# A change to a kernel

A Trainium2 kernel in raw Bass. Each change is traced through the code before it is run; then its result is given, and at the end why.

## The inputs

From the reference program:

~~~python
kernel_name = 'mk_seq_postln_d1_jaxref_r4_1a34f2'
~~~

The reference program's inputs, by name, type and shape:

~~~text
L0_attn_x: float32 [4, 1024, 256]
L0_attn_Wq: float32 [256, 256]
L0_attn_Wk: float32 [256, 256]
L0_attn_Wv: float32 [256, 256]
L0_attn_Wo: float32 [256, 256]
L0_ffn_ln_w: float32 [256]
L0_ffn_ln_b: float32 [256]
L0_ffn_router_w: float32 [256, 8]
L0_ffn_gate_w: float32 [8, 256, 512]
L0_ffn_up_w: float32 [8, 256, 512]
L0_ffn_down_w: float32 [8, 512, 256]
L0_ffn_sh_gate: float32 [256, 512]
L0_ffn_sh_up: float32 [256, 512]
L0_ffn_sh_down: float32 [512, 256]
~~~

## The kernel

This version passes the check below. Parts that the changes do not touch are left out, as marked.

~~~python
# ... lines 1 to 4 stand in the diff
F32 = mybir.dt.float32
BF16 = mybir.dt.bfloat16
I32 = mybir.dt.int32
ALU = mybir.AluOpType
ACT = mybir.ActivationFunctionType
X = mybir.AxisListType.X
P = 128
BATCH, SEQ, D = 4, 1024, 256
HEADS = 16
DK = D // HEADS
TOKENS = BATCH * SEQ
DC = D // P
BLOCK = 512
BT = BLOCK // P
BLOCKS = TOKENS // BLOCK
TILES = TOKENS // P
SEQ_TILES = SEQ // P
GROUP = 4
GROUPS = HEADS // GROUP
UNITS = BATCH * GROUPS
GD = GROUP * DK
THETA = 10000.0
EPS = 1e-5
NEG = -3.0e38
PARTS = 3
K_PART = [0, 0, 1, 1, 0, 2]
Q_PART = [0, 1, 0, 1, 2, 0]
ROWS = DK * len(K_PART)
ROWS_MAX = ROWS + PARTS
EXPERTS = 8
INNER = 512
IC = INNER // P
REGION = TOKENS + P
SLOTS = TILES + EXPERTS
def wait(eng, semaphore, value):
    if not isinstance(value, int) or value > 0:
        eng.wait_ge(semaphore, value)
def stand(eng, marker):
    eng.sem_inc(marker, 1)
class Bufs:
    def __init__(self, nc, ctx):
        self.nc, self.ctx = nc, ctx
    def sb(self, name, shape, dtype=F32):
        return self.ctx.enter_context(self.nc.sbuf_tensor(name, shape, dtype))
    def ps(self, name, shape, dtype=F32):
        return self.ctx.enter_context(self.nc.psum_tensor(name, shape, dtype))
    def sem(self, name):
        return self.ctx.enter_context(self.nc.semaphore(name))
def project(nc, io, keep, scratch):
    ident = keep["ident"]
    v_all = keep["v_all"]
    ROPE_TILES = 2 * DC
    with ExitStack() as ctx:
        b = Bufs(nc, ctx)
        w_raw = b.sb("w_raw", [P, 4, DC, D])
        w_t = b.sb("w_t", [P, 3, DC, D])
        cos = b.sb("cos_sb", [P, SEQ])
        sin = b.sb("sin_sb", [P, SEQ])
        x_in = b.sb("x_in", [P, 2, BT, D])
        x_t = b.sb("x_t", [P, 2, DC, BLOCK])
        raw = b.sb("raw", [P, 2, BLOCK])
        swapped = b.sb("swapped", [P, 2, BLOCK])
        cosed = b.sb("cosed", [P, 2, BLOCK])
        rot = b.sb("rot", [P, 2, BLOCK])
        rest = b.sb("rest", [P, 2, BLOCK])
        parts = b.sb("parts", [P, ROPE_TILES, PARTS, BLOCK], BF16)
        turn_ps = b.ps("turn_ps", [P, DC, BLOCK])
        qk_ps = b.ps("qk_ps", [P, ROPE_TILES, BLOCK])
        v_ps = b.ps("v_ps", [P, BT, D])
        w_in = b.sem("w_in")
        tables_in = b.sem("tables_in")
        x_loaded = [b.sem("x_loaded0"), b.sem("x_loaded1")]
        ident_half, ident_made = b.sem("ident_half"), b.sem("ident_made")
        w_turned, w_kept = b.sem("w_turned"), b.sem("w_kept")
        x_turned = b.sem("x_turned")
        xt_first, xt_second = b.sem("xt_first"), b.sem("xt_second")
        qk_done, v_done = b.sem("qk_done"), b.sem("v_done")
        v_kept = b.sem("v_kept")
        raw_ready, cos_ready = b.sem("raw_ready"), b.sem("cos_ready")
        swap_ready, sin_ready, rot_ready = b.sem("swap_ready"), b.sem("sin_ready"), b.sem("rot_ready")
# ... lines 85 to 91 left out
        def _(sp):
# ... lines 93 to 99 left out
            def store(i, odd, batch):
                for q in range(ROPE_TILES):
                    wait(sp, low_ready, ROPE_TILES * i + q + 1)
                    which, chunk = q // DC, q % DC
                    for g in range(P // GD):
                        unit = batch * GROUPS + chunk * (P // GD) + g
                        dst = scratch["qk"][which][unit]
                        sp.dma_start(dst[:, :, bass.ds(odd * BLOCK, BLOCK)].rearrange("s r t -> r s t"),
# ... lines 108 to 122 left out
        def _(pe):
# ... lines 124 to 143 left out
            def project_qk(i, odd):
                pe.wait_ge(xt_first, i + 1)
                pe.wait_ge(xt_second, i + 1)
                for q in range(ROPE_TILES):
                    which, o = q // DC, q % DC
                    wait(pe, raw_ready, ROPE_TILES * (i - 1) + q + 1)
                    for c in range(DC):
                        last = nc.tensor.matmul(qk_ps[:, q], w_t[:, which, c, o * P:(o + 1) * P],
# ... lines 152 to 175 left out
        def _(act):
# ... lines 177 to 187 left out
            def rope(i, odd, batch):
                for s in range(ROPE_TILES + 2):
# ... lines 190 to 199 left out
                    if s >= 2:
                        q = s - 2
                        act.wait_ge(rest_ready, ROPE_TILES * i + q + 1)
                        nc.scalar.copy(parts[:, q, 1], rest[:, q % 2]).then_inc(mid_ready, 1)
# ... lines 204 to 222 left out
        def _(dve):
# ... lines 224 to 228 left out
            def rope(i, odd):
                for s in range(ROPE_TILES + 2):
                    if s < ROPE_TILES:
# ... lines 232 to 234 left out
                        stand(dve, dve_stood)
                        nc.vector.stream_shuffle(swapped[:, s % 2], raw[:, s % 2], swap).then_inc(swap_ready, 1)
                        dve.wait_ge(swap_ready, k + 1)
                        nc.vector.tensor_tensor(swapped[:, s % 2], swapped[:, s % 2],
                                                sin[:, odd * BLOCK:(odd + 1) * BLOCK],
                                                ALU.mult).then_inc(sin_ready, 1)
                    if s >= 2:
                        q = s - 2
                        dve.wait_ge(mid_ready, ROPE_TILES * i + q + 1)
                        nc.vector.tensor_tensor(parts[:, q, 2], rest[:, q % 2], parts[:, q, 1],
                                                ALU.subtract).then_inc(low_ready, 1)
                    if s < ROPE_TILES:
                        dve.wait_ge(cos_ready, k + 1)
                        dve.wait_ge(sin_ready, k + 1)
                        wait(dve, rest_ready, k - 1)
                        nc.vector.tensor_tensor(rot[:, s % 2], cosed[:, s % 2], swapped[:, s % 2],
                                                ALU.add).then_inc(rot_ready, 1)
            dve.wait_ge(tables_in, 32)
            copy_xt(0, 0)
            def step(batch):
                rope(2 * batch, 0)
                copy_xt(2 * batch + 1, 1)
                rope(2 * batch + 1, 1)
                if not (isinstance(batch, int) and batch == BATCH - 1):
                    copy_xt(2 * batch + 2, 0)
            step(0)
            with dve.Fori(1, BATCH - 1) as batch:
                step(batch)
            step(BATCH - 1)
        @block.gpsimd
        def _(pool):
            nc.gpsimd.memset(ident[:], 0.0).then_inc(ident_half, 1)
            pool.wait_ge(ident_half, 1)
            nc.gpsimd.affine_select(out=ident[:], in_=ident[:], compare_op=ALU.not_equal, fill=1.0, base=0,
                                    pattern=[[-1, P]], channel_multiplier=1).then_inc(ident_made, 1)
            pool.wait_ge(tables_in, 32)
            def step(batch):
                for odd in range(2):
                    i = 2 * batch + odd
                    for s in range(ROPE_TILES + 1):
                        if s < ROPE_TILES:
                            k = ROPE_TILES * i + s
                            pool.wait_ge(raw_ready, k + 1)
                            wait(pool, rot_ready, k - 1)
                            nc.gpsimd.tensor_tensor(cosed[:, s % 2], raw[:, s % 2],
                                                    cos[:, odd * BLOCK:(odd + 1) * BLOCK],
                                                    ALU.mult).then_inc(cos_ready, 1)
                        if s >= 1:
                            q = s - 1
                            k = ROPE_TILES * i + q
                            pool.wait_ge(high_ready, k + 1)
                            wait(pool, low_ready, k - 1)
                            nc.gpsimd.tensor_tensor(rest[:, q % 2], rot[:, q % 2], parts[:, q, 0],
                                                    ALU.subtract).then_inc(rest_ready, 1)
            step(0)
            with pool.Fori(1, BATCH - 1) as batch:
                step(batch)
            step(BATCH - 1)
def rope_tables():
    dim = np.arange(0, DK, 2, dtype=np.float32)
    inv_freq = (np.float32(1.0) / np.power(np.float32(THETA), dim / np.float32(DK))).astype(np.float32)
    angle = np.arange(SEQ, dtype=np.float32)[None, :] * np.repeat(inv_freq, 2)[:, None]
    sign = np.where(np.arange(DK) % 2 == 0, -1.0, 1.0).astype(np.float32)[:, None]
    return np.tile(np.cos(angle), (P // DK, 1)), np.tile(np.sin(angle) * sign, (P // DK, 1))
class Unit:
    RING = 3
    def __init__(self, i, slot, turn):
        self.i, self.slot, self.turn = i, slot, turn
    def ahead(self, k):
        return Unit(self.i + k, (self.slot + k) % self.RING, self.turn + (self.slot + k) // self.RING)
    def exists(self):
        return not isinstance(self.i, int) or self.i < UNITS
    @staticmethod
    def number(i):
        return Unit(i, i % Unit.RING, i // Unit.RING)
def each_unit(eng, step):
    for i in range(2):
        step(Unit.number(i))
    with eng.Fori(0, (UNITS - 4) // Unit.RING) as turn:
        for k in range(2, 2 + Unit.RING):
# ... lines 315 to 320 stand in the diff
    pieces = []
    for t in range(SEQ_TILES):
        for chunk in range(t // BT + 1):
# ... lines 324 to 337 stand in the diff
    with ExitStack() as ctx:
        b = Bufs(nc, ctx)
        k_stack = b.sb("k_stack", [P, RING, GROUP, SEQ], BF16)
        q_stack = b.sb("q_stack", [P, RING, GROUP, SEQ], BF16)
        probs = b.sb("probs", [P, RING, GROUP, BLOCK])
        v_ones = b.sb("v_ones", [P, RING, SEQ_TILES, GROUP, 2 * DK])
        maxima = b.sb("maxima", [P, RING, 2, GROUP, SEQ_TILES])
        neg_max = b.sb("neg_max", [GROUP * SEQ_TILES, P])
        neg_rest = b.sb("neg_rest", [GROUP * SEQ_TILES, P])
        neg_parts = b.sb("neg_parts", [GROUP * SEQ_TILES, PARTS, P], BF16)
        out_t = b.sb("out_t", [P, 2, BLOCK])
        recip = b.sb("recip", [P, 2, BT, GROUP])
        heads_out = b.sb("heads_out", [P, 2, BT, GROUP, DK])
        ident_bf = b.sb("ident_bf", [P, P], BF16)
        mask = b.sb("mask", [P, P], BF16)
        scores_ps = b.ps("scores_ps", [P, 2, 2, BLOCK])
        max_ps = b.ps("max_ps", [P, 2, BLOCK])
        out_ps = b.ps("out_ps", [P, BLOCK])
        turn_ps = b.ps("turn_ps2", [P, BT, P])
        loaded = [b.sem(f"stacks_loaded{r}") for r in range(RING)]
        neg_loaded = b.sem("neg_loaded")
        consts_half, consts_made, k_ones = b.sem("consts_half"), b.sem("consts_made"), b.sem("k_ones")
        piece_done, piece_reduced = b.sem("piece_done"), b.sem("piece_reduced")
        combined, max_turned = b.sem("combined"), b.sem("max_turned")
        neg_copied, neg_split = b.sem("neg_copied"), b.sem("neg_split")
        v_grouped = b.sem("v_grouped")
        scores_done, exp_done, masked = b.sem("scores_done"), b.sem("exp_done"), b.sem("masked")
        pv_done, out_copied = b.sem("pv_done"), b.sem("out_copied")
        out_turned, recip_done, normed = b.sem("out_turned"), b.sem("recip_done"), b.sem("normed")
        heads_stored = [b.sem("heads_stored0"), b.sem("heads_stored1")]
        pool_stood = b.sem("pool_stood")
        block = ctx.enter_context(nc.Block())
        @block.sync
        def _(sp):
            def load(u):
                if not u.exists():
                    return
                wait(sp, scores_done, 2 * STEPS * (u.i - 2))
                for stack, part, src in ((k_stack, K_PART, scratch["qk"][1]), (q_stack, Q_PART, scratch["qk"][0])):
                    for e, n in enumerate(part):
                        sp.dma_start(stack[e * DK:(e + 1) * DK, u.slot],
                                     src[u.i, n].rearrange("(h d) t -> d h t", d=DK)).then_inc(loaded[u.slot], 16)
            def send_neg(u):
                if not u.exists():
                    return
                sp.wait_ge(neg_split, 4 * (u.i + 1))
                for n in range(PARTS):
                    dst = q_stack[ROWS + n:ROWS + n + 1, u.slot]
                    sp.dma_start(dst.rearrange("o h (t c) -> o (h t) c", c=P),
                                 neg_parts[:, n]).then_inc(neg_loaded, 16)
            def store_heads(u, c):
                if isinstance(u.i, int) and u.i < 0:
                    return
                sp.wait_ge(normed, 2 * u.i + c + 1)
                sp.dma_start(scratch["heads"][u.i, c],
                             heads_out[:, c].rearrange("p t h d -> p (t h d)")).then_inc(heads_stored[c], 16)
            def step(u):
                load(u.ahead(2))
                store_heads(u.ahead(-1), 1)
                store_heads(u, 0)
                send_neg(u.ahead(1))
            load(Unit.number(0))
            load(Unit.number(1))
            send_neg(Unit.number(0))
            each_unit(sp, step)
            store_heads(Unit.number(UNITS - 1), 1)
            for c in range(2):
# ... lines 405 to 414 stand in the diff
                    wait(pe, piece_reduced, PIECES * u.i + n - 1)
                    for k in range(heads):
                        bank = max_ps[:, n % 2, k * keys:(k + 1) * keys]
                        diagonal = chunk == t // BT
                        last = nc.tensor.matmul(bank, q_stack[:ROWS, u.slot, h0 + k, t * P:(t + 1) * P],
                                                k_stack[:ROWS, u.slot, h0 + k, chunk * BLOCK:chunk * BLOCK + keys],
                                                start=True, stop=not diagonal)
                        if diagonal:
                            last = nc.tensor.matmul(bank[:, keys - P:], ident_bf[:], mask[:],
                                                    start=False, stop=True)
                    last.then_inc(piece_done, 1)
            def turn_max(u):
                if not u.exists():
                    return
                pe.wait_ge(combined, u.i + 1)
                wait(pe, normed, 2 * u.i - 1)
# ... lines 431 to 466 stand in the diff
                pe.wait_ge(out_copied, 2 * u.i + c + 1)
                wait(pe, normed, 2 * u.i + c)
                if c == 1:
                    wait_neg = u.ahead(1)
                    if wait_neg.exists():
                        pe.wait_ge(neg_copied, wait_neg.i + 1)
                for t in range(BT):
# ... lines 474 to 502 stand in the diff
            def exp(u, s):
                c, mt, n0 = steps[s]
                wait(act, pv_done, STEPS * u.i + s - 2)
                for pair in range(2):
                    act.wait_ge(scores_done, 2 * (STEPS * u.i + s) + pair + 1)
                    nc.scalar.activation(probs[:, s % RING, 2 * pair:2 * pair + 2, n0:],
                                         scores_ps[:, pair, :, n0:], ACT.Exp).then_inc(exp_done, 1)
            def copy_out(u, c):
                if isinstance(u.i, int) and u.i < 0:
                    return
                act.wait_ge(pv_done, STEPS * u.i + (BT if c == 0 else STEPS))
                wait(act, out_turned, 2 * u.i + c - 1)
                nc.scalar.copy(out_t[:, c], out_ps[:]).then_inc(out_copied, 1)
            def negate(u):
                if not u.exists():
                    return
                act.wait_ge(max_turned, u.i + 1)
                wait(act, neg_split, 4 * u.i)
                nc.scalar.mul(neg_max[:], turn_ps[:GROUP * SEQ_TILES, 0], -1.0).then_inc(neg_copied, 1)
            def load_weights(u):
                if isinstance(u.i, int) or u.slot == 1:
                    return
                name, turn = ("gate", u.turn) if u.slot == 2 else ("up", u.turn - 1)
                for k in range(PER_TURN):
                    e = PER_TURN * turn + k
                    act.dma_start(keep[name][:, bass.ds(e, 1)], io[f"{name}_w"][bass.ds(e, 1)].rearrange(
                        "e (c p) n -> p e c n", p=P)).then_inc(keep["weights_in"], 16)
            def step(u):
                for s in range(STEPS):
                    if s == 1:
                        copy_out(u.ahead(-1), 1)
                    if s == 5:
                        copy_out(u, 0)
                    if s == 8:
                        load_weights(u)
                    if s == 9:
                        negate(u.ahead(1))
                    exp(u, s)
            negate(Unit.number(0))
            each_unit(act, step)
# ... lines 543 to 552 stand in the diff
                    dve.wait_ge(piece_done, PIECES * u.i + n + 1)
                    nc.vector.tensor_reduce(maxima[:, u.slot, chunk, h0:h0 + heads, t],
                                            max_ps[:, n % 2, :heads * keys].rearrange("p (h k) -> p h k", h=heads),
                                            X, ALU.max).then_inc(piece_reduced, 1)
            def combine(u):
                if not u.exists():
                    return
                dve.wait_ge(piece_reduced, PIECES * (u.i + 1))
                both = maxima[:, u.slot, :, :, BT:]
                nc.vector.tensor_tensor(both[:, 0], both[:, 0], both[:, 1], ALU.max).then_inc(combined, 1)
            def normalise(u, c):
                if isinstance(u.i, int) and u.i < 0:
                    return
                k = 2 * u.i + c
                dve.wait_ge(out_turned, k + 1)
                wait(dve, heads_stored[c], 16 * u.i)
                rows = turn_ps[:].rearrange("p t (h e) -> p t h e", h=GROUP)
                nc.vector.reciprocal(recip[:, c], rows[:, :, :, DK]).then_inc(recip_done, 1)
                dve.wait_ge(recip_done, k + 1)
                nc.vector.tensor_tensor(heads_out[:, c], rows[:, :, :, :DK],
# ... lines 573 to 606 stand in the diff
                wait(pool, pv_done, STEPS * (u.i - 2))
                stand(pool, pool_stood)
                nc.gpsimd.tensor_copy(v_ones[:, u.slot, :, :, :DK],
                                      v_all[:, u.i].rearrange("p t (h d) -> p t h d", h=GROUP)).then_inc(v_grouped, 1)
            def split_neg(u):
                if not u.exists():
                    return
                n = 4 * u.i
                pool.wait_ge(neg_copied, u.i + 1)
                wait(pool, neg_loaded, 16 * PARTS * u.i)
                stand(pool, pool_stood)
                nc.gpsimd.tensor_copy(neg_parts[:, 0], neg_max[:]).then_inc(neg_split, 1)
                pool.wait_ge(neg_split, n + 1)
                nc.gpsimd.tensor_tensor(neg_rest[:], neg_max[:], neg_parts[:, 0], ALU.subtract).then_inc(neg_split, 1)
                pool.wait_ge(neg_split, n + 2)
                stand(pool, pool_stood)
                nc.gpsimd.tensor_copy(neg_parts[:, 1], neg_rest[:]).then_inc(neg_split, 1)
                pool.wait_ge(neg_split, n + 3)
                nc.gpsimd.tensor_tensor(neg_parts[:, 2], neg_rest[:], neg_parts[:, 1], ALU.subtract).then_inc(neg_split, 1)
            def drop_later_keys(u, s):
                c, mt, n0 = steps[s]
                pool.wait_ge(exp_done, 2 * (STEPS * u.i + s) + 2)
                stand(pool, pool_stood)
                tile = probs[:, s % RING, :, n0:n0 + P]
                nc.gpsimd.affine_select(out=tile, in_=tile, compare_op=ALU.is_ge, fill=0.0, base=0,
                                        pattern=[[0, GROUP], [1, P]], channel_multiplier=-1).then_inc(masked, 1)
            def step(u):
                for s in range(STEPS):
                    if s in DIAGONAL:
                        drop_later_keys(u, s)
                    if s == 8:
# ... lines 638 to 644 stand in the diff
def by_batch(eng, step):
    step(0)
    with eng.Fori(1, BATCH - 1) as batch:
        step(batch)
    step(BATCH - 1)
def mix(nc, io, keep, scratch):
    ident, wo_t, acc = keep["ident"], keep["wo_t"], keep["acc"]
    chosen_all, rank_all, counts = keep["chosen_all"], keep["rank_all"], keep["counts"]
    with ExitStack() as ctx:
        b = Bufs(nc, ctx)
        sh_gate = b.sb("sh_gate_sb", [P, DC, INNER])
        sh_up = b.sb("sh_up_sb", [P, DC, INNER])
        sh_down = b.sb("sh_down_sb", [P, IC, D])
        router = b.sb("router_sb", [P, DC, EXPERTS])
        ln_w = b.sb("ln_w_sb", [P, D])
        ln_b = b.sb("ln_b_sb", [P, D])
        res = b.sb("res", [P, 2, BT, D])
        heads = b.sb("heads_in", [P, 2, BT, GROUPS, GD])
        heads_t = b.sb("heads_t", [P, DC, BLOCK])
        x1 = b.sb("x1", [P, 2, BT, D])
        xf = b.sb("xf", [P, BT, D])
        xf_t = b.sb("xf_t", [P, 2, DC, BLOCK])
        row = b.sb("row", [P, BT, D])
        silu = b.sb("silu", [P, 2, INNER])
        hidden = b.sb("hidden", [P, 2, INNER])
        hidden_t = b.sb("hidden_t", [P, 2, INNER])
        stats = b.sb("stats", [P, BT, 6])
        moments = b.sb("moments", [P, BT, 2])
        var_eps = b.sb("var_eps", [P, BT])
        rstd = b.sb("rstd", [P, BT])
        minus_half = b.sb("minus_half", [P, BT])
        top = b.sb("top", [P, BT])
        score = b.sb("score", [P, 2, BT])
        is_top = b.sb("is_top", [P, BT, EXPERTS])
        candidate = b.sb("candidate", [P, BT, EXPERTS])
        number = b.sb("number", [P, BT, EXPERTS])
        number_i = b.sb("number_i", [P, BT, EXPERTS], I32)
        first = b.sb("first", [P, BT])
        chosen = b.sb("chosen", [P, BT, EXPERTS])
        chosen_bf = b.sb("chosen_bf", [P, BT + 1, EXPERTS], BF16)
        rank = b.sb("rank", [P, BT, EXPERTS])
        place = b.sb("place", [P, BT])
        place_i = b.sb("place_i", [P, 2, BT], I32)
        before = b.sb("before", [P, P], BF16)
        ones = b.sb("ones", [P, P], BF16)
        front_ps = b.ps("front_ps", [P, DC, BLOCK])
        gate_ps = b.ps("gate_ps", [P, 2, INNER])
        up_ps = b.ps("up_ps", [P, 2, INNER])
        hidden_ps = b.ps("hidden_ps", [P, INNER])
        down_ps = b.ps("down_ps", [P, D])
        ffn_in, small_in = b.sem("ffn_in"), b.sem("small_in")
        res_in = [b.sem("res_in0"), b.sem("res_in1")]
        heads_in = [b.sem("heads_in0"), b.sem("heads_in1")]
        const_step, vec_const = b.sem("const_step"), b.sem("vec_const")
        heads_turned, heads_t_kept = b.sem("heads_turned"), b.sem("heads_t_kept")
        wo_done, x1_made, xf_made = b.sem("wo_done"), b.sem("x1_made"), b.sem("xf_made")
        xf_turned, xf_t_kept = b.sem("xf_turned"), b.sem("xf_t_kept")
        routed, chosen_made, ranked, placed = (
            b.sem("routed"), b.sem("chosen_made"), b.sem("ranked"), b.sem("placed"))
        moments_made, rstd_made = b.sem("moments_made"), b.sem("rstd_made")
        pool_step = b.sem("pool_step")
        top_made, tanh_made, score_made, row_made, scattered = (
            b.sem("top_made"), b.sem("tanh_made"), b.sem("score_made"), b.sem("row_made"), b.sem("scattered"))
        front_step = b.sem("front_step")
        gate_done, up_done, silu_made, hidden_made = (
            b.sem("gate_done"), b.sem("up_done"), b.sem("silu_made"), b.sem("hidden_made"))
        hidden_turned, hidden_t_kept, down_done, added = (
            b.sem("hidden_turned"), b.sem("hidden_t_kept"), b.sem("down_done"), b.sem("added"))
        block = ctx.enter_context(nc.Block())
        x_blocks = io["x"].rearrange("(n t p) d -> n p t d", t=BT, p=P)
        dve_stood, pool_stood = b.sem("dve_stood"), b.sem("pool_stood")
        VEC_STEPS = 16
        @block.sync
        def _(sp):
            def load(i, batch, odd):
                wait(sp, xf_made, i - 1)
                wait(sp, heads_turned, i - 1)
                sp.dma_start(res[:, odd], x_blocks[i]).then_inc(res_in[odd], 16)
                for g in range(GROUPS):
                    sp.dma_start(heads[:, odd, :, g], scratch["heads"][batch * GROUPS + g, odd].rearrange(
# ... lines 725 to 738 left out
        def _(pe):
# ... lines 740 to 844 left out
        def _(act):
# ... lines 846 to 856 left out
            def scale_rows(i, batch, odd):
                act.wait_ge(top_made, i + 1)
                nc.scalar.activation(score[:, 0], top[:], ACT.Tanh, scale=0.5).then_inc(tanh_made, 1)
                act.wait_ge(score_made, i + 1)
                wait(act, scattered, 16 * BT * i)
                for t in range(BT):
                    last = nc.scalar.activation(row[:, t], xf[:, t], ACT.Copy, scale=score[:, 1, t:t + 1])
# ... lines 864 to 896 left out
        def _(dve):
# ... lines 898 to 938 left out
            def choose(i, batch, odd):
# ... lines 940 to 946 left out
                link(i, nc.vector.scalar_tensor_tensor(candidate[:], is_top[:], -float(EXPERTS), number[:],
                                                       ALU.mult, ALU.add))
                link(i, nc.vector.tensor_reduce(first[:], candidate[:], X, ALU.min))
                link(i, nc.vector.tensor_scalar(first[:], first[:], float(EXPERTS), None, ALU.add))
                link(i, nc.vector.tensor_tensor(chosen[:], number[:], first[:].unsqueeze(2).to_broadcast(wide),
# ... lines 952 to 957 left out
                nc.vector.tensor_scalar(score[:, 1], score[:, 0], 0.5, 0.5, ALU.mult, ALU.add).then_inc(score_made, 1)
            def find_place(i, batch, odd):
# ... lines 960 to 967 left out
                link(i, nc.vector.scalar_tensor_tensor(place[:], first[:], float(REGION),
# ... lines 969 to 1013 left out
        def _(pool):
# ... lines 1015 to 1020 left out
            nc.gpsimd.tensor_copy(number[:], number_i[:]).then_inc(const_step, 1)
# ... lines 1022 to 1024 left out
            def make_rstd(i, which):
                k = 2 * i + which
# ... lines 1027 to 1050 left out
def experts(nc, io, keep, scratch, out):
    ident, acc, gate_w, up_w, down_w = keep["ident"], keep["acc"], keep["gate"], keep["up"], keep["down"]
    chosen_all, rank_all, counts = keep["chosen_all"], keep["rank_all"], keep["counts"]
    with ExitStack() as ctx:
# ... lines 1055 to 1066 left out
        slot = b.sb("slot", [P, SLOTS])
        begun = b.sb("begun", [P, SLOTS, EXPERTS])
# ... lines 1069 to 1111 left out
        def by_pair(eng, step):
            step(0)
            with eng.Fori(1, SLOTS // 2 - 1) as pair:
                step(pair)
# ... lines 1116 to 1119 left out
        def _(sp):
            def load(j, odd, pair):
# ... lines 1122 to 1133 left out
            def step(pair):
                load(2 * pair + 2, 0, pair + 1)
                store(2 * pair, 0)
                load(2 * pair + 3, 1, pair + 1)
                store(2 * pair + 1, 1)
# ... lines 1139 to 1148 left out
        def _(pe):
            def turn_rows(j, odd, pair):
                if not inside(j):
                    return
                pe.wait_ge(rows_in[odd], 16 * (pair + 1))
# ... lines 1154 to 1183 left out
            def step(pair):
                for odd in range(2):
                    j = 2 * pair + odd
# ... lines 1187 to 1190 left out
                    turn_rows(j + 2, odd, pair + 1)
# ... lines 1192 to 1200 left out
        def _(act):
# ... lines 1202 to 1215 left out
            def step(pair):
                for odd in range(2):
                    j = 2 * pair + odd
# ... lines 1219 to 1226 left out
        def _(dve):
            count = [0]
            def link(instruction):
                count[0] += 1
                instruction.then_inc(table_step, 1)
                dve.wait_ge(table_step, count[0])
# ... lines 1233 to 1242 left out
            link(nc.vector.tensor_copy(slot[:], slot_i[:]))
            link(nc.vector.tensor_scalar(base[:, 0:1], ends[:, EXPERTS - 1:], -1.0, None, ALU.add))
            link(nc.vector.tensor_scalar(slot[:], slot[:], base[:, 0:1], None, ALU.min))
            wide = [P, SLOTS, EXPERTS]
            starts_wide = starts[:].unsqueeze(1).to_broadcast(wide)
            link(nc.vector.tensor_tensor(begun[:], starts_wide, slot[:].unsqueeze(2).to_broadcast(wide), ALU.is_le))
            link(nc.vector.tensor_reduce(owner[:], begun[:], X, ALU.add))
            link(nc.vector.tensor_scalar(owner[:], owner[:], -1.0, None, ALU.add))
            link(nc.vector.tensor_copy(owner_i[:], owner[:]))
            link(nc.vector.tensor_tensor(begun[:], begun[:], starts_wide, ALU.mult))
            link(nc.vector.tensor_reduce(base[:], begun[:], X, ALU.max))
            link(nc.vector.tensor_tensor(base[:], slot[:], base[:], ALU.subtract))
# ... lines 1255 to 1270 left out
            def keep_result(j, odd, pair):
                dve.wait_ge(down_done, j + 1)
                wait(dve, result_stored[odd], 16 * pair)
                nc.vector.tensor_copy(result[:, odd], down_ps[:]).then_inc(result_made, 1)
            def step(pair):
                for odd in range(2):
                    j = 2 * pair + odd
                    times_up(j + 1, 1 - odd)
                    keep_result(j, odd, pair)
# ... lines 1280 to 1310 left out
        def _(pool):
# ... lines 1312 to 1345 left out
def layer(nc, io, out):
    scratch = {
        "qk": [nc.dram_tensor(f"{n}_parts", [UNITS, PARTS, GD, SEQ], BF16).ap() for n in "qk"],
        "heads": nc.dram_tensor("heads_rows", [UNITS, 2, P, BT * GD], F32).ap(),
# ... lines 1350 to 1352 left out
    with ExitStack() as ctx:
# ... lines 1354 to 1363 left out
        keep["v_all"] = shared[:].rearrange("p (u t e) -> p u t e", u=UNITS, t=SEQ_TILES)
# ... lines 1365 to 1379 left out
def kernel(**inputs):
    from concourse import bacc
    from concourse.bass_utils import run_bass_kernel_spmd
# ... lines 1383 to 1393 left out
~~~

## The check

Each version is built for the chip and then run in the instruction-level simulator with its race detector on. The run must end, and the outputs must be finite and agree with the reference within bounds. A version can fail by a data race, a semaphore race, a deadlock, NaN or inf, wrong values, a read of memory that it has not written, or a refusal by the build. The simulator fills memory that was never written with NaN and refuses most reads of bytes that still belong to an earlier tile.

## Change 1, to the kernel above

~~~diff
--- before.py
+++ after.py
@@ -1,4 +1,5 @@
 from contextlib import ExitStack
+import itertools
 import concourse.bass as bass
 from concourse import mybir
 import numpy as np
@@ -315,6 +316,7 @@
             step(Unit(turn * Unit.RING + k, k % Unit.RING, turn + k // Unit.RING))
     for i in range(UNITS - 2, UNITS):
         step(Unit.number(i))
+OWN_STEPS = 8
 def attend_plan():
     order = [[0, 3, 2, 1], [0, 4, 5, 6, 7, 1, 2, 3]]
     steps = [(c, mt, max(mt - BT * c, 0) * P) for c in range(2) for mt in order[c]]
@@ -324,14 +326,21 @@
             keys = min((t + 1) * P - chunk * BLOCK, BLOCK)
             heads = {P: 4, 2 * P: 2}.get(keys, 1)
             pieces += [(h, heads, t, chunk, keys) for h in range(0, GROUP, heads)]
-    rest, early = [4, 1, 2, 3, 4, 4, 3, 3], [2, 4, 4, 4]
-    assert sum(rest) + sum(early) == len(pieces) and len(rest + early) == len(steps)
-    return steps, pieces, rest, early
+    width = [BLOCK - n0 for _, _, n0 in steps]
+    work = []
+    for s in range(len(steps)):
+        work += [width[s], width[s], width[s - 1], width[s - 1]]
+    until = [round(len(pieces) * d / sum(work)) for d in itertools.accumulate(work)]
+    early = len(pieces) - until[4 * OWN_STEPS - 1]
+    places = []
+    for begin, end in zip([0] + until, until):
+        places.append([(k + early) % len(pieces) for k in range(begin, end)])
+    return steps, pieces, places, early
 def attend(nc, io, keep, scratch):
     ident, v_all = keep["ident"], keep["v_all"]
     RING = Unit.RING
-    steps, pieces, rest, early = attend_plan()
-    STEPS, PIECES, EARLY = len(steps), len(pieces), sum(early)
+    steps, pieces, places, EARLY = attend_plan()
+    STEPS, PIECES = len(steps), len(pieces)
     DIAGONAL = [s for s, (c, mt, _) in enumerate(steps) if mt >= BT * c]
     STACK_DMAS = 2 * len(K_PART)
     PER_TURN = EXPERTS // ((UNITS - 4) // RING)
@@ -405,10 +414,10 @@
                 sp.wait_ge(heads_stored[c], 16 * UNITS)
         @block.tensor
         def _(pe):
-            def find_max(u, first, count):
+            def find_max(u, which):
                 if not u.exists():
                     return
-                for n in range(first, first + count):
+                for n in which:
                     h0, heads, t, chunk, keys = pieces[n]
                     if n == 0:
                         pe.wait_ge(loaded[u.slot], 16 * STACK_DMAS * (u.turn + 1))
@@ -431,36 +440,37 @@
                 nc.tensor.transpose(turn_ps[:GROUP * SEQ_TILES, 0],
                                     maxima[:, u.slot, 0].rearrange("p h t -> p (h t)"),
                                     ident[:]).then_inc(max_turned, 1)
-            def score(u, s):
+            def score(u, s, pair):
                 c, mt, n0 = steps[s]
-                if s == 0:
+                if s == 0 and pair == 0:
                     pe.wait_ge(neg_loaded, 16 * PARTS * (u.i + 1))
-                for pair in range(2):
-                    wait(pe, exp_done, 2 * (STEPS * u.i + s) + pair - 1)
-                    for k in range(2):
-                        h = 2 * pair + k
-                        last = nc.tensor.matmul(scores_ps[:, pair, k, n0:],
-                                                k_stack[:ROWS_MAX, u.slot, h, mt * P:(mt + 1) * P],
-                                                q_stack[:ROWS_MAX, u.slot, h, c * BLOCK + n0:(c + 1) * BLOCK],
-                                                start=True, stop=True)
-                    last.then_inc(scores_done, 1)
-            def times_v(u, s):
+                wait(pe, exp_done, 2 * (STEPS * u.i + s) + pair - 1)
+                for k in range(2):
+                    h = 2 * pair + k
+                    last = nc.tensor.matmul(scores_ps[:, pair, k, n0:],
+                                            k_stack[:ROWS_MAX, u.slot, h, mt * P:(mt + 1) * P],
+                                            q_stack[:ROWS_MAX, u.slot, h, c * BLOCK + n0:(c + 1) * BLOCK],
+                                            start=True, stop=True)
+                last.then_inc(scores_done, 1)
+            def times_v(u, s, pair):
                 if isinstance(u.i, int) and u.i < 0:
                     return
                 c, mt, n0 = steps[s]
-                if s == 0:
-                    pe.wait_ge(v_grouped, u.i + 1)
-                if mt == 0:
-                    wait(pe, out_copied, 2 * u.i + c)
-                if s in DIAGONAL:
-                    pe.wait_ge(masked, len(DIAGONAL) * u.i + DIAGONAL.index(s) + 1)
-                else:
-                    pe.wait_ge(exp_done, 2 * (STEPS * u.i + s) + 2)
+                if pair == 0:
+                    if s == 0:
+                        pe.wait_ge(v_grouped, u.i + 1)
+                    if mt == 0:
+                        wait(pe, out_copied, 2 * u.i + c)
+                    if s in DIAGONAL:
+                        pe.wait_ge(masked, len(DIAGONAL) * u.i + DIAGONAL.index(s) + 1)
+                    else:
+                        pe.wait_ge(exp_done, 2 * (STEPS * u.i + s) + 2)
                 last_of_chunk = s + 1 == STEPS or steps[s + 1][0] != c
-                for h in range(GROUP):
+                for h in range(2 * pair, 2 * pair + 2):
                     last = nc.tensor.matmul(out_ps[32 * h:32 * h + 32, n0:], v_ones[:, u.slot, mt, h],
                                             probs[:, s % RING, h, n0:], start=(mt == 0), stop=last_of_chunk)
-                last.then_inc(pv_done, 1)
+                if pair == 1:
+                    last.then_inc(pv_done, 1)
             def turn_out(u, c):
                 if isinstance(u.i, int) and u.i < 0:
                     return
@@ -474,29 +484,32 @@
                     last = nc.tensor.transpose(turn_ps[:, t], out_t[:, c, t * P:(t + 1) * P], ident[:])
                 last.then_inc(out_turned, 1)
             def step(u):
-                begun = PIECES - sum(rest)
                 for s in range(STEPS):
+                    behind = u if s else u.ahead(-1)
+                    ahead = u.ahead(1) if s < OWN_STEPS else u.ahead(2)
                     if s == 2:
                         turn_out(u.ahead(-1), 1)
                     if s == 6:
                         turn_out(u, 0)
                     if s == 9:
                         turn_max(u.ahead(1))
-                    score(u, s)
-                    if s < len(rest):
-                        find_max(u.ahead(1), begun, rest[s])
-                        begun += rest[s]
-                    else:
-                        n = s - len(rest)
-                        find_max(u.ahead(2), sum(early[:n]), early[n])
-                    times_v(u if s else u.ahead(-1), (s - 1) % STEPS)
-            pe.wait_ge(consts_made, 3)
+                    score(u, s, 0)
+                    find_max(ahead, places[4 * s])
+                    score(u, s, 1)
+                    find_max(ahead, places[4 * s + 1])
+                    times_v(behind, (s - 1) % STEPS, 0)
+                    find_max(ahead, places[4 * s + 2])
+                    times_v(behind, (s - 1) % STEPS, 1)
+                    find_max(ahead, places[4 * s + 3])
+            pe.wait_ge(consts_made, 2)
+            find_max(Unit.number(0), range(PIECES))
+            find_max(Unit.number(1), range(2))
+            turn_max(Unit.number(0))
+            find_max(Unit.number(1), range(2, EARLY))
             pe.wait_ge(k_ones, 1)
-            find_max(Unit.number(0), 0, PIECES)
-            find_max(Unit.number(1), 0, EARLY)
-            turn_max(Unit.number(0))
             each_unit(pe, step)
-            times_v(Unit.number(UNITS - 1), STEPS - 1)
+            for pair in range(2):
+                times_v(Unit.number(UNITS - 1), STEPS - 1, pair)
             turn_out(Unit.number(UNITS - 1), 1)
         @block.scalar
         def _(act):
@@ -543,10 +556,10 @@
             copy_out(Unit.number(UNITS - 1), 1)
         @block.vector
         def _(dve):
-            def reduce(u, first, count):
+            def reduce(u, which):
                 if not u.exists():
                     return
-                for n in range(first, first + count):
+                for n in which:
                     h0, heads, t, chunk, keys = pieces[n]
                     if n == 0:
                         wait(dve, max_turned, u.i - 2)
@@ -573,34 +586,29 @@
                                         recip[:, c].unsqueeze(3).to_broadcast([P, BT, GROUP, DK]),
                                         ALU.mult).then_inc(normed, 1)
             def step(u):
-                begun = PIECES - sum(rest)
                 for s in range(STEPS):
                     if s == 3:
                         normalise(u.ahead(-1), 1)
                     if s == 7:
                         normalise(u, 0)
-                    if s == 8:
+                    if s == OWN_STEPS:
                         combine(u.ahead(1))
-                    if s < len(rest):
-                        reduce(u.ahead(1), begun, rest[s])
-                        begun += rest[s]
-                    else:
-                        n = s - len(rest)
-                        reduce(u.ahead(2), sum(early[:n]), early[n])
-            nc.vector.memset(k_stack[ROWS:ROWS_MAX], 1.0).then_inc(k_ones, 1)
-            reduce(Unit.number(0), 0, PIECES)
+                    for slot in range(4 * s, 4 * s + 4):
+                        reduce(u.ahead(1) if s < OWN_STEPS else u.ahead(2), places[slot])
+            reduce(Unit.number(0), range(PIECES))
             combine(Unit.number(0))
-            reduce(Unit.number(1), 0, EARLY)
+            reduce(Unit.number(1), range(EARLY))
             each_unit(dve, step)
             normalise(Unit.number(UNITS - 1), 1)
         @block.gpsimd
         def _(pool):
-            nc.gpsimd.memset(v_ones[:], 1.0).then_inc(consts_made, 1)
+            nc.gpsimd.memset(mask[:], 0.0).then_inc(consts_half, 1)
             nc.gpsimd.tensor_copy(ident_bf[:], ident[:]).then_inc(consts_made, 1)
-            nc.gpsimd.memset(mask[:], 0.0).then_inc(consts_half, 1)
             pool.wait_ge(consts_half, 1)
             nc.gpsimd.affine_select(out=mask[:], in_=mask[:], compare_op=ALU.is_ge, fill=NEG, base=0,
                                     pattern=[[-1, P]], channel_multiplier=1).then_inc(consts_made, 1)
+            nc.gpsimd.memset(v_ones[:], 1.0).then_inc(consts_made, 1)
+            nc.gpsimd.memset(k_stack[ROWS:ROWS_MAX], 1.0).then_inc(k_ones, 1)
             def group_v(u):
                 if not u.exists():
                     return
@@ -638,7 +646,7 @@
                         group_v(u.ahead(1))
                     if s == 9:
                         split_neg(u.ahead(1))
-            pool.wait_ge(consts_made, 1)
+            pool.wait_ge(consts_made, 3)
             group_v(Unit.number(0))
             split_neg(Unit.number(0))
             each_unit(pool, step)
~~~

### Trace

1. The diff, hunk by hunk.
- Imports `itertools`; adds `OWN_STEPS = 8`.
- `attend_plan`: `rest`/`early` lists become 48 `places` (piece indices) and an integer `EARLY`.
- `find_max` and `reduce` take a list of pieces (`max_ps`, `maxima`, `piece_done`, `piece_reduced`).
- `score` and `times_v` are split by `pair` (`scores_ps`, `out_ps`, `scores_done`, `pv_done`).
- PE `step` interleaves four `find_max` calls; the PE prologue waits `consts_made` 2 instead of 3, puts `turn_max(0)` after two pieces of unit 1, and moves the `k_ones` wait later.
- DVE follows `places` and loses the `k_stack` memset.
- Pool: new order mask memset, `ident_bf` copy, select, `v_ones` memset, `k_stack` memset; its own wait on `consts_made` becomes 3.

2. The plan in numbers. Pieces: t=0 gives 1, t=1 gives 2, t=2 and t=3 give 4 each, t=4 gives 4+1, t=5 gives 4+2, t=6 and t=7 give 8 each: 38, matching the old 24+14. Widths for steps 0..11: 512,128,256,384,512,512,384,256,128,512,512,512, sum 4608; `sum(work)` = 18432. Per step the work is 2(w[s]+w[s-1]): 2048, 1280, 768, 1280, 1792, 2048, 1792, 1280 for s=0..7, total 12288. `until[31]` = round(38·2/3) = 25, so `EARLY` = 13. Slots 0..31 hold k=0..24, pieces 13..37 of unit u+1; slots 32..47 hold k=25..37, pieces (k+13)%38 = 0..12 of unit u+2. Each piece appears once, ascending.

3. Do PE and DVE agree on piece order? Both use `places[4*s..4*s+3]` with the same unit choice, and both prologues do unit 0 fully, then unit 1 pieces 0..12. `piece_done` reaches 38·u.i+n+1 at piece n; `wait(pe, piece_reduced, PIECES * u.i + n - 1)` guards bank n%2, and 38 is even, so parity carries across units. `combine(u+1)` at s=8 needs 38(u.i+2), reached after slot 31, earlier in the DVE stream.

4. PE prologue. `turn_max(0)` waits `combined` ≥ 1; DVE gives it after its 38 reduces and `combine(0)`, neither depending on unit 1. Unit 1 pieces 0 and 1 wait `piece_reduced` 37 and 38, met by unit 0's reduces. Piece 2 waits 39, DVE's reduce of unit 1 piece 0, whose `wait(dve, max_turned, u.i - 2)` is -1 and skipped. No cycle arises.

5. Cycles in the steady step? DVE `normalise(u-1,1)` at s=3 waits `out_turned` from PE at s=2; before it PE needs only reduces of slots 0..7, which DVE issues at s=0,1. `normalise(u,0)` at s=7 pairs with `turn_out` at s=6 likewise. `turn_max(u+1)` at s=9 waits `combined` from DVE s=8, which needs PE's slots up to 31. `turn_out(u-1,1)` waits `out_copied`, from ACT at s=1 after `pv_done` ≥ 12·u.i, given by `times_v(behind, 11, 1)` at PE s=0. Each wait points backwards in both streams.

6. `pv_done` still increments once per step, on head 3's matmul; matmuls complete in program order per the Trainium skill's TensorE page, so it covers heads 0..2. Pair 1 sits behind pair 0's waits in the same PE stream. `find_max` between the pairs writes `max_ps`, other banks than `out_ps`, so the four quadrant groups of `out_ps` keep their bits. `scores_done` stays two per step, with unchanged `exp_done` values.

7. `consts_made` on PE. Increments now come from the `ident_bf` copy, the select, and the `v_ones` memset. PE waits 2 and then reads `ident_bf` and `mask` at piece 0 (t=0, diagonal). Can 2 be met without the select? The select is issued behind `pool.wait_ge(consts_half, 1)`, the `v_ones` memset after it. Each Q7 core runs its queue in order and an instruction completes when all eight cores finish, so the increments follow the order copy, select, memset; value 2 means copy and select. Pool's own wait for 3 covers the `v_ones` memset before `group_v(0)` overwrites `v_ones[:, slot, :, :, :DK]`. PE reads the ones columns only after `v_grouped`, which follows that wait.

8. The moved memset `nc.gpsimd.memset(k_stack[ROWS:ROWS_MAX], 1.0)`: partitions 96..98, SBUF, bf16, legal for GpSimd, starting on a quadrant. The loads write partitions 0..95 only. The prologue `find_max` reads `[:ROWS]`; the first read of `[:ROWS_MAX]` is `score(0,0,0)`, behind `pe.wait_ge(k_ones, 1)`. Its Pool neighbours touch `v_ones`, not `k_stack`.

9. Stack reuse. `load(u+2)` overwrites the slot of unit u-1 after `scores_done` ≥ 24·u.i, the last score of unit u-1. `find_max` reads of unit u-1 ended during step u-2, earlier on PE. `find_max(u+2)` piece 0 at s=8 waits `loaded`. `send_neg(u+1)` writes partitions 96..98 of `q_stack`, disjoint from `find_max` reads; its previous reader is unit u-2's score, and the chain `neg_split`, `neg_copied`, `max_turned` passes through PE after it.

10. `turn_ps` use by `turn_max`. `wait(pe, normed, 2 * u.i - 1)` for unit u+1 is 2u+1, the `normalise(u,0)` count, unchanged. In the prologue `turn_max(0)` is the first writer; ACT `negate(0)` reads after `max_turned` 1, and the next write, `turn_out(0,0)` at s=6, is ordered through `neg_loaded` at s=0. While ACT reads that bank, PE writes only `max_ps`. `maxima` slot reuse: reduce of unit u+2 piece 0 waits `max_turned` ≥ u.i, that is `turn_max(u-1)`, the reader of that slot.

11. Loop and ends. Inside `Fori`, `places` are Python lists, and empty ones emit nothing. For u=14, `ahead(2)` = 16 does not exist and both engines return; for u=15 `ahead(1)` likewise. The tail runs both pairs of step 11, bringing `pv_done` to 192, which `copy_out(15,1)` needs. The `loaded` wait at n==0 occurs in `range(2)` for unit 1, value 16·12·1.

12. Weighing. Counts, orders and banks stay consistent, and no fault was followed to a failure. The riskiest new access is PE's read of `ident_bf` and `mask` under `pe.wait_ge(consts_made, 2)`, where a third increment is unordered with the wait but arrives after the two needed, per step 7. The moved ones rows are closed by `pe.wait_ge(k_ones, 1)`. The forecast is a pass, with a semaphore race on `consts_made` as the residual risk.

Verdict before the run: it passes the check (chance of passing: 77 in 100).

### Result

The version failed with a data race.

~~~text
RaceCondition: Serialization hazard (Pool instruction with Q7 core 6 writing SBUF partitions 96-111 then Pool instruction with Q7 core 0 writing SBUF partitions 96-111): the earlier instruction is Pool instruction #75 and engine Pool is only synchronized with Pool instructions through #72 when the current instruction issues; two Q7 cores both reading, or both writing, the same 16 SBUF partitions at the same time can corrupt data and hang the Pool engine (seen on trn2 hardware). Make the Pool engine wait for the earlier instruction's completion before it issues the current one.
Earlier instruction:
I-5835 :  PL Memset out=[dt.float32@v_ones_set:[[3072, 128], [1, 3072]]] mode=Const constant=1065353216  update:S[consts_made]++1
Current instruction:
I-5836 :  PL Memset out=[dt.bfloat16@k_stack_set+1179648:[[12288, 3], [1, 12288]]] mode=Const constant=16256  update:S[k_ones]++1
~~~

## Trying a fix

The message names two neighbouring Pool memsets. The earlier, #75, fills `v_ones[:]` from partition 0, so Q7 core 6 writes partitions 96-111. The current one fills `k_stack[ROWS:ROWS_MAX]`, three partitions from 96; cores count from the operand's start, so core 0 writes there. The only wait between, none after `consts_half`, leaves Pool synchronized through #72. The change set this off by moving the `k_stack` memset from DVE to Pool. The same slip follows it: `group_v(0)` copies into `v_ones` from partition 0, core 6 on partitions 96-111 again, and no line waits for `k_ones`. A repair needs Pool waits on both sides: `consts_made` 3 before the memset, `k_ones` 1 after it. Waiting keeps the memset on Pool, as the change intends.

~~~diff
--- before.py
+++ after.py
@@ -609,4 +609,5 @@
                                     pattern=[[-1, P]], channel_multiplier=1).then_inc(consts_made, 1)
             nc.gpsimd.memset(v_ones[:], 1.0).then_inc(consts_made, 1)
+            pool.wait_ge(consts_made, 3)
             nc.gpsimd.memset(k_stack[ROWS:ROWS_MAX], 1.0).then_inc(k_ones, 1)
             def group_v(u):
@@ -647,5 +648,5 @@
                     if s == 9:
                         split_neg(u.ahead(1))
-            pool.wait_ge(consts_made, 3)
+            pool.wait_ge(k_ones, 1)
             group_v(Unit.number(0))
             split_neg(Unit.number(0))
~~~

The copy, select and `v_ones` memset all complete before the `k_stack` memset issues, and that memset completes before `group_v(0)`. Three increments reach `consts_made` and one reaches `k_ones`, all from earlier Pool instructions, so neither wait can deadlock. PE's wait for 2 still relies on Pool completion order, as the passing version's wait for 1 did. The main risk is a second fault in the interleaved PE stream that the early stop hid. Chance of passing: 87 in 100.

The patched version passed the check.

The run confirms that the version with both waits passes; it was not run on a chip, and neither wait was tested alone. The patch cures the fault and gives up any overlap of the `k_stack` memset with its Pool neighbours. Moving that memset back to `nc.vector` would also mend it, but would undo a line of the change. The cause's "The only wait between" is false: no wait stands between the two memsets; that on `consts_half` precedes both. Its "no line waits for `k_ones`" is also false: PE has `pe.wait_ge(k_ones, 1)`; it was Pool that had no such wait.

## Why change 1 failed

Two Q7 cores both reading, or both writing, the same 16 SBUF partitions at once is a hazard even in different tensors; the rule comes from the message, which reports corruption and Pool hangs on trn2 hardware. The Trainium skill's "GPSIMD Engine Reference" states that consecutive Pool instructions are no barrier between cores. In the original kernel the `k_stack` memset ran on `nc.vector`, so it formed no Q7 pair.

The trace in hindsight. Step 8 reached the line and closed it with "Its Pool neighbours touch `v_ones`, not `k_stack`." It assumed that different tensors cannot conflict, and it did not ask which core serves partition 96 in each instruction. The code showed the risk: `ROWS` is 96, while the neighbours' operands start at partition 0.

Step 7's "Pool's own wait for 3 covers the `v_ones` memset" is true, but leaves the `k_stack` memset unordered with `group_v(0)`.

Step 12 named `pe.wait_ge(consts_made, 2)` as the riskiest new access; the patched version keeps that line and the check raised nothing there, which settles nothing about the chip. By "The moved ones rows are closed by `pe.wait_ge(k_ones, 1)`", step 12 took one ordering for all: that wait puts PE's read after the memset, but orders nothing between the memset and the Pool instructions beside it.

The counts recount correctly: 38 pieces, `sum(work)` 18432, `until[31]` 25, `EARLY` 13, `pv_done` 192.

To carry over. When an instruction moves to GpSimd, compare its partitions and each operand's start partition, not its tensor name, with those of the Pool instructions before and after it. Where different Q7 cores would both read, or both write, the same 16 partitions, look for a Pool wait on the earlier instruction's completion.
